# Causal mask for the attention row maxima moved from a TensorE mask matmul to a fused add-and-max reduction on VectorE

A Trainium2 kernel in raw Bass, reviewed for correctness before it was run.

## The reference

~~~python
import numpy as np
import jax
import jax.numpy as jnp
def _softmax(x, axis=-1):
    return jax.nn.softmax(x, axis=axis)
def _gelu(x):
    return jax.nn.gelu(x, approximate=True)
def _silu(x):
    return jax.nn.silu(x)
def _sigmoid(x):
    return jax.nn.sigmoid(x)
def _layernorm(x, axis=-1, eps=1e-05):
    m = jnp.mean(x, axis=axis, keepdims=True)
    v = jnp.var(x, axis=axis, keepdims=True)
    return (x - m) / jnp.sqrt(v + eps)
def _scatter_add(tgt, idx, src, axis=0):
    return tgt.at[idx].add(src)
def _segment_sum(src, seg, n):
    return jax.ops.segment_sum(src, seg, n)
kernel_name = 'mk_vit_tower_cls_d1_tok_img1024_r4_bb9454'
def setup_inputs(seed: int=0):
    np.random.seed(seed)
    _w = jnp.asarray
    def _rec_inputs():
        import jax
        import jax.numpy as jnp
        _rk = jax.random.key(seed)
        x = jax.random.uniform(jax.random.fold_in(_rk, 1), (32, 3, 256, 256), jnp.float32, 0.0, 1)
        cls_tok = 0.02 * jax.random.normal(jax.random.fold_in(_rk, 5), (1, 1, 256), jnp.float32)
        return (x, cls_tok)
    x, cls_tok = _rec_inputs()
    def _L0_tok_setup():
        import jax, jax.numpy as jnp
        import numpy as np
        _GRAY_W = (0.2989, 0.587, 0.114)
        key = jax.random.key(seed)
        x = jax.random.uniform(key, (32, 3, 256, 256), dtype=jnp.float32)
        sx = jnp.array([[-3.0, 0.0, 3.0], [-10.0, 0.0, 10.0], [-3.0, 0.0, 3.0]], dtype=jnp.float32)
        scharr = jnp.stack([sx, sx.T])[:, None, :, :]
        return {'x': x, 'scharr': scharr}
    _L0_tok_all = _L0_tok_setup()
    _L0_tok_in = {k: v for k, v in _L0_tok_all.items() if k in ('scharr',)}
    del _L0_tok_all
    def _L0_attn_setup():
        import math
        import jax, jax.numpy as jnp
        import numpy as np
        B, T, C, H = (4, 512, 256, 16)
        key = jax.random.key(seed)
        ks = jax.random.split(key, 5)
        s = 1.0 / math.sqrt(C)
        return {'x': jax.random.normal(ks[0], (B, T, C), jnp.float32), 'w_qkv': jax.random.normal(ks[1], (C, 3 * C), jnp.float32) * s, 'b_qkv': jax.random.normal(ks[2], (3 * C,), jnp.float32) * 0.01, 'w_out': jax.random.normal(ks[3], (C, C), jnp.float32) * s, 'b_out': jax.random.normal(ks[4], (C,), jnp.float32) * 0.01}
    _L0_attn_all = _L0_attn_setup()
    _L0_attn_in = {k: v for k, v in _L0_attn_all.items() if k in ('w_qkv', 'b_qkv', 'w_out', 'b_out')}
    del _L0_attn_all
    def _L0_ffn_setup():
        import jax, jax.numpy as jnp
        import numpy as np
        QMAX = 127.0
        def _ste_round(v):
            return v + jax.lax.stop_gradient(jnp.round(v) - v)
        def _act_fake_quant(x, clip_factor):
            scale = jax.nn.sigmoid(clip_factor) * jnp.max(jnp.abs(x)) / QMAX
            return jnp.clip(_ste_round(x / scale), -QMAX - 1.0, QMAX) * scale
        def _weight_fake_quant(w):
            scale = jnp.max(jnp.abs(w), axis=1, keepdims=True) / QMAX
            return jnp.clip(_ste_round(w / scale), -QMAX - 1.0, QMAX) * scale
        key = jax.random.key(seed)
        k1, k2, k3, k4 = jax.random.split(key, 4)
        B, S, H, I = (8, 2048, 256, 704)
        return {'x': jax.random.normal(k1, (B, S, H), dtype=jnp.float32), 'clip_x': jnp.full((1,), 4.0, dtype=jnp.float32), 'clip_down': jnp.full((1,), 4.0, dtype=jnp.float32), 'w_gate': jax.random.normal(k2, (I, H), dtype=jnp.float32) * 0.02, 'w_up': jax.random.normal(k3, (I, H), dtype=jnp.float32) * 0.02, 'w_down': jax.random.normal(k4, (H, I), dtype=jnp.float32) * 0.02}
    _L0_ffn_all = _L0_ffn_setup()
    _L0_ffn_in = {k: v for k, v in _L0_ffn_all.items() if k in ('clip_x', 'clip_down', 'w_gate', 'w_up', 'w_down')}
    del _L0_ffn_all
    return {'x': x, 'cls_tok': cls_tok, 'L0_tok_scharr': _L0_tok_in['scharr'], 'L0_attn_w_qkv': _L0_attn_in['w_qkv'], 'L0_attn_b_qkv': _L0_attn_in['b_qkv'], 'L0_attn_w_out': _L0_attn_in['w_out'], 'L0_attn_b_out': _L0_attn_in['b_out'], 'L0_ffn_clip_x': _L0_ffn_in['clip_x'], 'L0_ffn_clip_down': _L0_ffn_in['clip_down'], 'L0_ffn_w_gate': _L0_ffn_in['w_gate'], 'L0_ffn_w_up': _L0_ffn_in['w_up'], 'L0_ffn_w_down': _L0_ffn_in['w_down']}
def reference(x, cls_tok, L0_tok_scharr, L0_attn_w_qkv, L0_attn_b_qkv, L0_attn_w_out, L0_attn_b_out, L0_ffn_clip_x, L0_ffn_clip_down, L0_ffn_w_gate, L0_ffn_w_up, L0_ffn_w_down):
    import jax
    import jax.numpy as jnp
    def _L0_tok_ref(x, scharr):
        import jax, jax.numpy as jnp
        import numpy as np
        _GRAY_W = (0.2989, 0.587, 0.114)
        w = jnp.asarray(_GRAY_W, dtype=x.dtype)
        gray = jnp.einsum('bchw,c->bhw', x, w)[:, None]
        edges = jax.lax.conv_general_dilated(gray, scharr, window_strides=(1, 1), padding='SAME', dimension_numbers=('NCHW', 'OIHW', 'NCHW'))
        abs_edges = jnp.sqrt(jnp.square(edges))
        edge = abs_edges.sum(axis=1) / 2
        return edge
    def _L0_attn_ref(x, w_qkv, b_qkv, w_out, b_out):
        import math
        import jax, jax.numpy as jnp
        import numpy as np
        B, T, C, H = (4, 512, 256, 16)
        Bv, Tv, Cv = x.shape
        hd = Cv // H
        qkv = x @ w_qkv + b_qkv
        q, k, v = jnp.split(qkv, 3, axis=-1)
        def heads(t):
            return t.reshape(Bv, Tv, H, hd).transpose(0, 2, 1, 3)
        q, k, v = (heads(q), heads(k), heads(v))
        scale = 1.0 / math.sqrt(hd)
        att = jnp.einsum('bhqd,bhkd->bhqk', q, k) * scale
        causal = jnp.tril(jnp.ones((Tv, Tv), bool))
        att = jnp.where(causal[None, None], att, -jnp.inf)
        att = jax.nn.softmax(att, axis=-1)
        y = jnp.einsum('bhqk,bhkd->bhqd', att, v)
        y = y.transpose(0, 2, 1, 3).reshape(Bv, Tv, Cv)
        return y @ w_out + b_out
    def _L0_ffn_ref(x, clip_x, clip_down, w_gate, w_up, w_down):
        import jax, jax.numpy as jnp
        import numpy as np
        QMAX = 127.0
        def _ste_round(v):
            return v + jax.lax.stop_gradient(jnp.round(v) - v)
        def _act_fake_quant(x, clip_factor):
            scale = jax.nn.sigmoid(clip_factor) * jnp.max(jnp.abs(x)) / QMAX
            return jnp.clip(_ste_round(x / scale), -QMAX - 1.0, QMAX) * scale
        def _weight_fake_quant(w):
            scale = jnp.max(jnp.abs(w), axis=1, keepdims=True) / QMAX
            return jnp.clip(_ste_round(w / scale), -QMAX - 1.0, QMAX) * scale
        xq = _act_fake_quant(x, clip_x[0])
        gate = jnp.einsum('bsh,ih->bsi', xq, _weight_fake_quant(w_gate))
        up = jnp.einsum('bsh,ih->bsi', xq, _weight_fake_quant(w_up))
        h = _act_fake_quant(jax.nn.silu(gate) * up, clip_down[0])
        return jnp.einsum('bsi,hi->bsh', h, _weight_fake_quant(w_down))
    h = _L0_tok_ref(x, L0_tok_scharr)
    h = jnp.concatenate([jnp.broadcast_to(cls_tok, (h.shape[0], 1, h.shape[2])), h], axis=1)
    h = h + _L0_attn_ref(_layernorm(h, axis=-1), L0_attn_w_qkv, L0_attn_b_qkv, L0_attn_w_out, L0_attn_b_out)
    h = h + _L0_ffn_ref(_layernorm(h, axis=-1), L0_ffn_clip_x, L0_ffn_clip_down, L0_ffn_w_gate, L0_ffn_w_up, L0_ffn_w_down)
    return h
_drawn_inputs = setup_inputs
def setup_inputs(seed=0):
    import zlib
    import numpy as np
    out = dict(_drawn_inputs(seed))
    spreads = {}
    factors = {'L0_attn_b_qkv': 8.0,
     'L0_attn_b_out': 8.0,
     'L0_ffn_w_gate': 5.644,
     'L0_ffn_w_up': 5.587,
     'L0_ffn_w_down': 5.571}
    for name, (base, spread) in spreads.items():
        noise = np.random.default_rng([zlib.crc32(name.encode()), seed]).standard_normal(out[name].shape)
        drawn = base * np.exp(spread * noise) if base else spread * noise
        out[name] = jnp.asarray(drawn.astype(out[name].dtype))
    for name, factor in factors.items():
        out[name] = (out[name] * factor).astype(out[name].dtype)
    return out
~~~

## The kernel before

This version passed the check below.

Parts that the change does not touch are left out, as marked.

~~~python
import concourse.bass as bass
from concourse import mybir
from contextlib import ExitStack
import numpy as np
B, CH, IMG, D = 32, 3, 256, 256
T = IMG + 1
H, HD = 16, 16
I = 704
P = 128
QT = IMG // P
KC = D // P
KT = 3
KW = P
KFIRST = [0, KW, T - KW]
KEYS = [KW] * KT
Q0 = [0] + [KW * k - 1 for k in range(1, KT)]
QN = [IMG - q for q in Q0]
QAT = [sum(QN[:k]) for k in range(KT)]
QEND = QAT[-1] + QN[-1]
Q_SLOT, K_SLOT = (0, 1, 2, 0, 1, 0), (0, 0, 0, 1, 1, 2)
NS = len(Q_SLOT)
SR = NS * HD
S1, S0 = 0, T
SD = S0 + 1 - (S1 + P + 1)
GB, GR = 8, IMG // 8
GK = GR + 2
GRAY = (0.2989, 0.587, 0.114)
EPS = 1e-5
NEG = -1e30
QMAX = 127.0
MAGIC = 1.5 * 2.0 ** 23
IT = (I + P - 1) // P
IW = [min(P, I - P * k) for k in range(IT)]
TB = 512
NB = B * IMG // TB
C_ID, C_MS, C_SEL = 0, P, 2 * P
C_BAND = C_SEL + 2 * P
C_END = C_BAND + 3 * GR
def gst_row(dx, i):
    return GR * dx + i if i < GR else 3 * GR + 2 * dx + i - GR
def shape_constants():
    c = np.zeros((P, C_END), np.float32)
    p = np.arange(P)[:, None]
    c[:, C_ID:C_ID + P] = p == np.arange(P)
    c[:, C_MS:C_MS + P] = np.where(np.arange(P) > p, NEG, 0.0)
    for j in range(4):
        for g in range(4):
            first = C_SEL + P * (g // 2) + 32 * j + HD * (g % 2)
            c[4 * j + g, first:first + HD] = 1.0
    for dy in range(3):
        for dx in range(3):
            for r in range(GR):
                c[gst_row(dx, r + dy), C_BAND + GR * dy + r] = 1.0
    return c
def head_at(i):
    return 8 * (i % 2) + i // 2
def vit_tower(nc, x, cls_tok, scharr, w_qkv, b_qkv, w_out, b_out, clip_x, clip_down,
              w_gate, w_up, w_down, table, out):
    fp32, bf16 = mybir.dt.float32, mybir.dt.bfloat16
    ALU, ACT, AX = mybir.AluOpType, mybir.ActivationFunctionType, mybir.AxisListType
    gray_dram = nc.dram_tensor("gray_dram", [IMG + 2, IMG + 2], fp32, kind="Internal").ap()
    ctx = ExitStack()
    with ctx:
        def sb(name, shape, dt=fp32):
            return ctx.enter_context(nc.sbuf_tensor(name, shape, dt))
        def sem(name):
            return ctx.enter_context(nc.semaphore(name))
# ... lines 68 to 70 left out
        colmax = sb("colmax", [P, B * QT + 1])
        tab = sb("tab", [P, C_END])
        ident = tab[:, C_ID:C_ID + P]
        half = sb("half", [P, QT])
        one = sb("one", [P, P])
        crow = sb("crow", [1, 4, D])
# ... lines 77 to 82 left out
        kpart_ = sb("kpart", [P, 3 * KC * T], bf16)
        qpart_ = sb("qpart", [P, 3 * KC * IMG], bf16)
        kpart = kpart_[:, :].rearrange("p (s c t) -> p s c t", s=3, c=KC)
        qpart = qpart_[:, :].rearrange("p (s c t) -> p s c t", s=3, c=KC)
        wgT, wuT = [w[:, 0:KC * I].rearrange("p (c i) -> p c i", c=KC) for w in (kpart_, qpart_)]
        qst_ = sb("qst0", [P, H, IMG], bf16)
        qst = [qst_[0:SR + 2, :, :]]
        wdT = qst_[:, 0:IT, :]
        wsc = [sb("wg_sc", [P, IT]), sb("wu_sc", [P, IT]), sb("wd_sc", [P, KC])]
        winv = [sb("wg_inv", [P, IT]), sb("wu_inv", [P, IT]), sb("wd_inv", [P, KC])]
        sdiag = sb("sdiag", [P, KC, P])
        clip = sb("clip", [P, 2])
        attention = ctx.enter_context(ExitStack())
        def sb(name, shape, dt=fp32):
            return attention.enter_context(nc.sbuf_tensor(name, shape, dt))
        ident_b = sb("ident_b", [P, P], bf16)
        mask_s = sb("mask_s", [P, QT, P], bf16)
        wqkv = sb("wqkv", [P, KC, 3 * D])
        wop = sb("wop", [P, KC, D])
        bo_row = sb("bo_row", [P, D])
        bqk = sb("bqk", [P, 6])
        bq4 = sb("bq4", [P, KC])
        bv_row = sb("bv_row", [P, D])
        taps = sb("taps", [3 * GK, 2, 3])
        cw = sb("cw", [3 * GK, 2, GR])
        ccol = sb("ccol", [P, KC])
        kcls = sb("kcls", [P, 2, KC])
        vcls = sb("vcls", [1, D])
        vlast = sb("vlast", [1, D])
        cstat = sb("cstat", [1, 6 + 2])
        gray = sb("gray", [P, QT, IMG])
        gst = sb("gst", [3 * GK, GB, IMG])
# ... lines 115 to 119 left out
        st2 = sb("st2", [P, QT, 6])
        ag2 = sb("ag2", [P, QT, 2])
        ve2 = sb("ve2", [P, QT])
        passed = sb("passed", [P, QT])
        tick = sb("tick", [P, 4, QT])
        xhat = sb("xhat", [P, QT, D])
        x2 = sb("x2", [P, QT, D])
        wo = x2
        edge = sb("edge", [P, QT, D])
        xT = sb("xT", [P, KC, T])
        qr = sb("qr", [P, KC, IMG])
        kst = [sb(f"kst{i}", [SR + 2, H, T], bf16) for i in range(2)]
        qst.append(sb("qst1", [SR + 2, H, IMG], bf16))
        vaug = [sb(f"vaug{i}", [P, KT, H, 32]) for i in range(2)]
        mneg = sb("mneg", [P, QT, 2, 2, H // 2])
        mtop = sb("mtop", [P, 2, QT, H // 2], bf16)
        mpart = [sb(f"mpart{i}", [H, IMG], bf16) for i in range(2)]
        prob = sb("prob", [P, 2, 4, 512])
        yun = sb("yun", [P, 4, IMG])
        yn = sb("yn", [P, KC, IMG])
        den = sb("den", [H, IMG])
        def pb(name, shape):
            return attention.enter_context(nc.psum_tensor(name, shape, fp32))
        SX = pb("SX", [P, 2, 512])
        ST = pb("ST", [P, 2, 512])
        G = pb("G", [P, 2, 512])
        M = [pb(f"M{i}", [P, 512]) for i in range(2)]
        s_const = sem("s_const")
        s_wo = sem("s_wo")
        s_zero = sem("s_zero")
        s_init = sem("s_init")
        s_prep = sem("s_prep")
        s_bq4 = sem("s_bq4")
        s_cst = sem("s_cst")
# ... lines 154 to 178 left out
        s_done = sem("s_done")
        max_done = sem("max_done")
        mT_done = sem("mT_done")
        m_top, m_low = sem("m_top"), sem("m_low")
        msplit = sem("msplit")
        m_loaded = [sem(f"m_loaded{i}") for i in range(2)]
# ... lines 185 to 197 left out
        LN = 7
        XS = 4
# ... lines 200 to 212 left out
        LAST = 6
        HEAD, TAIL = 8, B - 2
# ... lines 215 to 229 left out
        TW = [(w, k) for w in range(2) for k in range(IT)] + [(2, k) for k in range(KC)]
        def w_ready(w, k):
            return w * (1 + 2 * 2 + 2 * IT) + (1 + 2 * 2 if w < 2 else 1 + 2) + 2 * (k + 1)
        W_READY = w_ready(2, KC - 1) + KC
        FIN = B + LAST - 1
        N_CONST, N_WO, N_INIT = 25, 10, 4 + 2 * (2 + KT - 1)
        block = attention.enter_context(nc.Block())
        @block.sync
        def _(sp):
            def const(dst, src, slow=False):
                sp.dma_start(dst, src, allow_slow_non_contiguous=slow).then_inc(s_const, 16)
            const(tab[:, :], table)
# ... lines 242 to 272 left out
            for col in (0, IMG + 1):
                for t in range(QT):
                    sp.dma_start(gray_dram[1 + P * t:1 + P * t + P, col:col + 1],
                                 zero[:, 0:1], allow_slow_non_contiguous=True).then_inc(s_zero, 16)
            sp.wait_ge(s_zero, 16 * 8)
            xv = x.rearrange("b c (t p) w -> b p c t w", p=P)
# ... lines 279 to 289 left out
            def step(n, par):
# ... lines 291 to 302 left out
                if valid(bW):
                    wait(sp, gray_saved, bW, 32, 32)
                    wait(sp, conv_done, bC, 2, 2)
                    for dx in range(3):
                        for row, k, at in ((0, GR, GR * dx), (GR, 2, 3 * GR + 2 * dx)):
                            src = bass.AP(gray_dram.tensor, dx + row * (IMG + 2),
                                          [[IMG + 2, k], [GR * (IMG + 2), GB], [1, IMG]])
                            sp.dma_start(gst[at:at + k, :, :], src).then_inc(gst_loaded, 16)
                max_rows(bS, par, 0)
                if valid(bS):
# ... lines 313 to 316 left out
                if valid(bP):
                    wait(sp, sT_done, bT, 8, 8)
                    wait(sp, k_low, bP, 1, 1)
                    for s, i in enumerate(K_SLOT):
                        sp.dma_start(kst[odd][s:SR:NS, :, :], kpart[:, i, :, :]).then_inc(kst_loaded[odd], 16)
                if valid(bT):
                    wait(sp, yun_ready, bT, 2, 2)
# ... lines 324 to 351 left out
        def _(pool):
# ... lines 353 to 361 left out
            for i in range(2):
                fill(vaug[i][:, :, :, :], 0.0)
                for k in range(KT - 1):
                    fill(vaug[i][:, k, :, HD:HD + 1], 1.0)
                fill(kst[i][SR:SR + 2, :, :], 1.0)
            pool.wait_ge(s_cst, 3)
            nc.gpsimd.tensor_tensor(cstat[:, 7:8], cstat[:, 7:8], half[0:1, 0:1], ALU.pow).then_inc(s_crs, 1)
            def select(b, g):
                if valid(b):
                    wait(pool, ticked, b - 1, 4, g + 1)
                    wait(pool, exp_done, b, 8, 2 * g + 2)
                    nc.gpsimd.tensor_tensor(tick[:, g, :], half[:, :], half[:, :], ALU.add).then_inc(ticked, 1)
                    p = prob[:, g % 2, :, 0:2 * IMG].rearrange("p j (k q) -> p j k q", k=2)[:, :, :, 0:P - 1]
                    nc.gpsimd.affine_select(p, p, [[0, 4], [-1, 2], [1, P - 1]], ALU.is_ge, 0.0, base=1,
                                            channel_multiplier=-1).then_inc(sel_done, 1)
            def step(n, par):
                bC, bP, bS, bT, bO = n - 2, n - 3, n - 4, n - 5, n - 6
                select(bT, 1)
                if valid(bS):
                    wait(pool, v_first, bS, 2, 1)
                    row = vcls[:, :].rearrange("p (h d) -> p h d", d=HD)
                    unit = one[0:1, 0:HD].rearrange("p (o d) -> p o d", o=1).broadcast_to([1, H, HD])
                    nc.gpsimd.tensor_tensor(vaug[par][0:1, 0, :, 0:HD], row, unit, ALU.mult).then_inc(v_ready, 1)
                if valid(bP):
                    wait(pool, kx_ready, bP, 4, 4)
# ... lines 387 to 398 left out
                if valid(bC):
                    wait(pool, ln1, bC, LN, LN)
                    wait(pool, xhat_done, bC - 1, 2, 2)
                    nc.gpsimd.tensor_tensor(rs1[:, :], ve1[:, :], half[:, :], ALU.pow).then_inc(rs1_done, 1)
                select(bT, 3)
                if valid(bP):
# ... lines 405 to 408 left out
                if valid(bO):
                    wait(pool, ln2, bO, LN, LN)
                    wait(pool, x2_step, bO - 1, XS, XS)
                    nc.gpsimd.tensor_tensor(rstd2[:, rows2(bO)], ve2[:, :], half[:, :], ALU.pow
                                            ).then_inc(rs2_done, 1)
                if valid(n):
                    wait(pool, gray_scaled, n, 3, 3)
                    wait(pool, gray_saved, n - 1, 32, 32)
                    src = lambda c: xin[par][:, c, :, :]
                    nc.gpsimd.tensor_tensor(gray[:, :, :], src(0), src(1), ALU.add).then_inc(gray_step, 1)
                    wait(pool, gray_step, n, 2, 1)
                    nc.gpsimd.tensor_tensor(gray[:, :, :], gray[:, :, :], src(2), ALU.add).then_inc(gray_step, 1)
            pipeline(pool, step)
        @block.scalar
        def _(act):
            act.wait_ge(s_const, 16 * N_CONST)
            nc.scalar.mul(bq4[:, :], bqk[:, 0:KC], HD ** -0.5).then_inc(s_bq4, 1)
            act.wait_ge(s_bq4, 1)
            act.wait_ge(s_prep, 11)
            def step(n, par):
                bC, bP, bS, bT = n - 2, n - 3, n - 4, n - 5
                def exponential(b, u):
                    if valid(b):
                        g = u // 2
                        wait(act, sT_done, b, 8, u + 1)
                        if u % 2 == 0:
                            if g >= 2:
                                wait(act, pv_done, b, 4, g - 1)
                            else:
                                wait(act, pv_done, b - 1, 4, 3 + g)
                        nc.scalar.activation(prob[:, g % 2, 2 * (u % 2):2 * (u % 2) + 2, 0:QEND],
                                             ST[:, :, 0:QEND], ACT.Exp).then_inc(exp_done, 1)
                def keys(m):
                    if valid(bP):
# ... lines 443 to 511 left out
            for i, (w, k) in enumerate(TW):
                act.wait_ge(w_pe, i + 1)
                if w < 2:
                    dst = (wgT, wuT)[w][:, :, P * k:P * k + IW[k]]
                    nc.scalar.activation(dst, SX[:, i % 2, 0:2 * P].rearrange("p (c i) -> p c i", c=KC)[:, :, 0:IW[k]],
                                         ACT.Copy, bias=-MAGIC).then_inc(w_copied, 1)
                else:
                    src = (SX, ST)[k]
                    nc.scalar.activation(wdT[:, 0:4, P * k:P * k + P],
                                         src[:, 0, :].rearrange("p (i o) -> p i o", o=P), ACT.Copy, bias=-MAGIC)
                    nc.scalar.activation(wdT[:, 4, P * k:P * k + P], src[:, 1, 0:P], ACT.Copy, bias=-MAGIC)
                    nc.scalar.activation(wdT[0:IW[-1], 5, P * k:P * k + P], src[0:IW[-1], 1, P:2 * P],
                                         ACT.Copy, bias=-MAGIC).then_inc(w_copied, 1)
        @block.vector
        def _(dve):
            dve.wait_ge(s_const, 16 * N_CONST)
            dve.wait_ge(s_init, N_INIT)
            wqk_raw = habs[:, :, :, :].rearrange("p t f w -> p t (f w)")
            for c in range(KC):
                for m in range(2 * KC):
                    last = nc.vector.tensor_copy(
                        wqkv[:, c, P * m:P * m + P].rearrange("p (d h) -> p d h", d=HD),
                        wqk_raw[:, c, P * m:P * m + P].rearrange("p (h d) -> p d h", d=HD))
            last.then_inc(s_prep, 1)
            nc.vector.tensor_copy(ident_b[:, :], ident).then_inc(s_prep, 1)
            for t in range(QT):
                nc.vector.tensor_copy(mask_s[:, t, :], tab[:, C_MS:C_MS + P]).then_inc(s_prep, 1)
            for f in range(2):
                for dy in range(3):
                    band = tab[0:3 * GK, C_BAND + GR * dy:C_BAND + GR * dy + GR]
                    dve.wait_ge(s_prep, 4 + 3 * f + dy)
                    if dy == 0:
                        nc.vector.tensor_scalar(cw[:, f, :], band, taps[:, f, dy:dy + 1], None, ALU.mult
                                                ).then_inc(s_prep, 1)
                    else:
                        nc.vector.scalar_tensor_tensor(cw[:, f, :], band, taps[:, f, dy:dy + 1], cw[:, f, :],
                                                       ALU.mult, ALU.add).then_inc(s_prep, 1)
            nc.vector.bn_stats(cstat[:, 0:6], crow[:, 0, :]).then_inc(s_cst, 1)
            dve.wait_ge(s_cst, 1)
            nc.vector.bn_aggr(cstat[:, 6:8], cstat[:, 0:6]).then_inc(s_cst, 1)
            dve.wait_ge(s_cst, 2)
            nc.vector.tensor_scalar(cstat[:, 7:8], cstat[:, 7:8], EPS, None, ALU.add).then_inc(s_cst, 1)
            dve.wait_ge(s_crs, 1)
            nc.vector.tensor_scalar(crow[:, 1, :], crow[:, 0, :], cstat[:, 6:7], cstat[:, 7:8],
                                    ALU.subtract, ALU.mult).then_inc(s_cst, 1)
            dve.wait_ge(s_cpe, 1)
            nc.vector.tensor_copy(xT[:, :, 0], G[:, 0, 0:KC]).then_inc(s_cst, 1)
            dve.wait_ge(s_cpe, 2)
            nc.vector.tensor_tensor(ccol[:, :], G[:, 0, 4:4 + KC], bqk[:, 2 * KC:3 * KC], ALU.add).then_inc(s_cst, 1)
            nc.vector.tensor_tensor(kcls[:, 0, :], G[:, 0, 8:8 + KC], bqk[:, KC:2 * KC], ALU.add).then_inc(s_kcls, 1)
            nc.vector.tensor_tensor(vcls[:, :], G[0:1, 1, D:2 * D], bv_row[0:1, :], ALU.add).then_inc(s_kcls, 1)
            dve.wait_ge(s_kcls, 2)
            nc.vector.tensor_copy(kpart[:, 0, :, 0], kcls[:, 0, :]).then_inc(s_kcls, 1)
# ... lines 565 to 569 left out
            nc.vector.tensor_tensor(kpart[:, 2, :, 0], kcls[:, 1, :], kpart[:, 1, :, 0], ALU.subtract
                                    ).then_inc(s_prep, 1)
            dve.wait_ge(s_cpe, 3)
            nc.vector.tensor_tensor(crow[:, 3, :], G[0:1, 1, 0:D], crow[:, 2, :], ALU.add).then_inc(s_cst, 1)
            dve.wait_ge(s_cst, 7)
            nc.vector.tensor_tensor(crow[:, 3, :], crow[:, 3, :], crow[:, 0, :], ALU.add).then_inc(s_cst, 1)
            dve.wait_ge(s_cst, 8)
            nc.vector.bn_stats(cstat[:, 0:6], crow[:, 3, :]).then_inc(s_cst, 1)
            dve.wait_ge(s_cst, 9)
            nc.vector.bn_aggr(cstat[:, 6:8], cstat[:, 0:6]).then_inc(s_cst, 4)
            def maxima(b, u):
                if valid(b):
                    wait(dve, s_done, b, 8, u + 1)
                    if u == 0:
                        wait(dve, mT_done, b - 1, 2, 2)
                    at = slice(2 * (u % 4), 2 * (u % 4) + 2)
                    nc.vector.tensor_reduce(mneg[:, 0, u // 4, 0, at], SX[:, :, S0:S0 + P + 1], AX.X, ALU.max,
                                            negate=True)
                    nc.vector.tensor_reduce(mneg[:, 1, u // 4, 0, at], SX[:, :, S1:S1 + T], AX.X, ALU.max,
                                            negate=True).then_inc(max_done, 1)
                    if u % 4 == 3:
                        m = mneg[:, :, u // 4, 0, :]
                        wait(dve, max_done, b, 8, u + 1)
                        nc.vector.tensor_copy(mtop[:, u // 4, :, :], m).then_inc(m_top, 1)
                        wait(dve, m_top, b, 2, u // 4 + 1)
                        nc.vector.tensor_tensor(mneg[:, :, u // 4, 1, :], m, mtop[:, u // 4, :, :], ALU.subtract
                                                ).then_inc(m_low, 1)
            def split(b, half_):
                if valid(b):
                    wait(dve, mT_done, b, 2, half_ + 1)
                    wait(dve, m_loaded[half_], b - 1, 32, 32)
                    nc.vector.tensor_copy(mpart[half_][:, :], M[1][0:H, 0:IMG]).then_inc(msplit, 1)
            bo2 = bo_row[:, :].rearrange("p (o d) -> p o d", o=1).broadcast_to([P, QT, D])
            def stats(b, rows, s, st, ag, var, ve, free, bias=None):
                wait(dve, s, b, LN, 1)
                if bias is None:
                    nc.vector.tensor_copy(passed[:, :], half[:, :])
                for t in range(QT):
                    nc.vector.bn_stats(st[:, t, :], rows(t)).then_inc(s, 1)
                wait(dve, s, b, LN, 3)
                if bias is not None:
                    nc.vector.tensor_tensor(h2[:, rows2(b), :], edge[:, :, :], bias, ALU.add)
                else:
                    nc.vector.tensor_copy(passed[:, :], half[:, :])
                for t in range(QT):
                    nc.vector.bn_aggr(ag(t), st[:, t, :]).then_inc(s, 1)
                wait(dve, s, b, LN, 5)
                free()
                nc.vector.tensor_scalar(ve[:, :], var, EPS, None, ALU.add).then_inc(s, 2)
            w_steps = [0]
            def go(ins):
# ... lines 621 to 623 left out
            def quantise(w):
                n = IT - 1 if w < 2 else KC
                if w < 2:
                    nc.vector.tensor_reduce(wsc[w][0:IW[-1], n:n + 1], wraw[w][0:IW[-1], n, :], AX.X, ALU.max,
                                            apply_absolute_value=True)
                go(nc.vector.tensor_reduce(wsc[w][:, 0:n], wraw[w][:, 0:n, :], AX.X, ALU.max,
                                                   apply_absolute_value=True))
                tiles = [(slice(0, P), slice(0, n))] + ([(slice(0, IW[-1]), slice(n, n + 1))] if w < 2 else [])
                for ps, ks in tiles:
                    go(nc.vector.tensor_scalar(wsc[w][ps, ks], wsc[w][ps, ks], 1 / QMAX, None, ALU.mult))
                    go(nc.vector.reciprocal(winv[w][ps, ks], wsc[w][ps, ks]))
                for k in range(n + (w < 2)):
                    r = slice(0, IW[k] if w < 2 else P)
                    go(nc.vector.tensor_scalar(wraw[w][r, k, :], wraw[w][r, k, :], winv[w][r, k:k + 1],
                                                       MAGIC, ALU.mult, ALU.add))
                    go(nc.vector.tensor_scalar(wraw[w][r, k, :], wraw[w][r, k, :], MAGIC + QMAX,
                                                       MAGIC - QMAX - 1, ALU.min, ALU.max))
                if w == 2:
                    for k in range(KC):
                        go(nc.vector.tensor_scalar(sdiag[:, k, :], ident, wsc[2][:, k:k + 1], None, ALU.mult))
            def step(n, par):
                bC, bP, bS, bT, bO = n - 2, n - 3, n - 4, n - 5, n - 6
# ... lines 646 to 665 left out
                if valid(bC):
                    wait(dve, abs_done, bC, 2, 2)
                    wait(dve, xhat_done, bC - 1, 2, 2)
                    nc.vector.tensor_tensor(edge[:, :, :], habs[:, :, 0, :], habs[:, :, 1, :], ALU.add
                                            ).then_inc(ln1, 1)
                    stats(bC, lambda t: edge[:, t, :], ln1, st1, lambda t: ag1[:, t, :], ag1[:, :, 1], ve1, lambda: wait(dve, rs1_done, bC - 1, 1, 1), bo2)
                split(bS, 0)
                maxima(bS, 4)
                if valid(bC):
                    wait(dve, rs1_done, bC, 1, 1)
                    wait(dve, xT_done, bC - 1, 1, 1)
                    for t in range(QT):
                        nc.vector.tensor_scalar(xhat[:, t, :], edge[:, t, :], ag1[:, t, 0:1], rs1[:, t:t + 1],
                                                ALU.subtract, ALU.mult).then_inc(xhat_done, 1)
                maxima(bS, 5)
                if valid(bO):
                    wait(dve, out_done, bO, 1, 1)
                    nc.vector.tensor_tensor(h2[:, rows2(bO), :], h2[:, rows2(bO), :],
                                            M[0][:, :].rearrange("p (t d) -> p t d", t=QT), ALU.add
                                            ).then_inc(ln2, 1)
                maxima(bS, 6)
# ... lines 687 to 689 left out
                if valid(bP):
# ... lines 691 to 693 left out
                    wait2(dve, v_placed, bP - 1, par, 16)
                    nc.vector.tensor_tensor(vlast[:, :], M[1][0:1, 0:D], bv_row[0:1, :], ALU.add).then_inc(v_last, 1)
                    for k in range(QT):
                        nc.vector.tensor_tensor(va[:, k, :, 0:HD],
                                                M[1][:, D * k:D * k + D].rearrange("p (h d) -> p h d", d=HD),
                                                bv_row[:, :].rearrange("p (h d) -> p h d", d=HD), ALU.add
                                                ).then_inc(v_first, 1)
                maxima(bS, 7)
                if valid(bO):
                    wait(dve, rs2_done, bO, 1, 1)
                    for t in range(QT):
                        nc.vector.tensor_scalar(x2[:, t, :], h2[:, row_of(bO, t), :].rearrange("p o d -> p (o d)"),
                                                ag2[:, t, 0:1], rstd2[:, row_of(bO, t)],
                                                ALU.subtract, ALU.mult).then_inc(x2_step, 1)
                    wait(dve, x2_step, bO, XS, 2)
                    nc.vector.tensor_reduce(colmax[:, rows2(bO)], x2[:, :, :], AX.X, ALU.max,
                                            apply_absolute_value=True)
                    nc.vector.tensor_copy(mean2[:, rows2(bO)], ag2[:, :, 0]).then_inc(x2_step, 2)
                if isinstance(n, int) and n == FIN - 1:
                    dve.wait_ge(w_loaded, 16 * 7)
                    quantise(0)
            pipeline(dve, step)
        @block.tensor
        def _(pe):
            mm = nc.tensor.matmul
            pe.wait_ge(s_const, 16 * N_CONST)
            pe.wait_ge(s_wo, 16 * N_WO)
            pe.wait_ge(s_init, N_INIT)
            pe.wait_ge(s_prep, 10)
            pe.wait_ge(s_cst, 4)
            for c in range(KC):
                last = mm(G[:, 0, c:c + 1], crow[:, 1, P * c:P * c + P], one[0:1, 0:1], start=True, stop=True)
            last.then_inc(s_cpe, 1)
            pe.wait_ge(s_cst, 5)
            for m in range(KC):
                for c in range(KC):
                    mm(G[:, 0, 4 + m:5 + m], wqkv[:, c, 2 * D + P * m:2 * D + P * m + P], xT[:, c, 0:1],
                       start=c == 0, stop=c == KC - 1)
            for m in range(KC):
                for c in range(KC):
                    mm(G[:, 0, 8 + m:9 + m], wqkv[:, c, D + P * m:D + P * m + P], xT[:, c, 0:1],
                       start=c == 0, stop=c == KC - 1)
            for c in range(KC):
                last = mm(G[0:1, 1, D:2 * D], xT[:, c, 0:1], wqkv[:, c, 2 * D:3 * D], start=c == 0, stop=c == KC - 1)
            last.then_inc(s_cpe, 1)
            pe.wait_ge(s_cst, 6)
            pe.wait_ge(s_kcls, 2)
            for m in range(KC):
                last = mm(G[0:1, 1, 0:D], ccol[:, m:m + 1], wo[:, m, :], start=m == 0, stop=m == KC - 1)
            last.then_inc(s_cpe, 1)
            pe.wait_ge(s_cst, 8)
            pe.wait_ge(s_prep, 11)
            def turn(tiles):
                for i in tiles:
                    w, k = TW[i]
                    pe.wait_ge(w_step, w_ready(w, k))
                    if i >= 2:
                        pe.wait_ge(w_copied, i - 1)
                    if w < 2:
                        for c in range(KC):
                            last = nc.tensor.transpose(SX[:, i % 2, P * c:P * c + IW[k]],
                                                       wraw[w][0:IW[k], k, P * c:P * c + P], ident[0:IW[k], 0:IW[k]])
                    else:
                        if k == 0:
                            pe.wait_ge(w_copied, i)
                        for j in range(IT):
                            last = nc.tensor.transpose((SX, ST)[k][0:IW[j], j // 4, P * (j % 4):P * (j % 4) + P],
                                                       wraw[w][:, k, P * j:P * j + IW[j]], ident)
                    last.then_inc(w_pe, 1)
            def step(n, par):
                bC, bP, bS, bT, bO = n - 2, n - 3, n - 4, n - 5, n - 6
                odd = 1 - par
                ends = isinstance(n, int)
                def scores(u):
                    if valid(bS):
                        if u >= 1:
                            wait(pe, max_done, bS, 8, u)
                        else:
                            wait(pe, max_done, bS - 1, 8, 8)
                            wait2(pe, kst_loaded, bS, par, 96)
                            wait2(pe, qst_loaded, bS, par, 96)
                        for r in range(2):
                            for t, at, k in ((1, S1, T), (0, S0, P + 1)):
                                mm(SX[:, r, at:at + k], qst[par][0:SR, 2 * u + r, P * t:P * t + P],
                                   kst[par][0:SR, 2 * u + r, 0:k], start=t == 1, stop=False)
                            o = SX[:, r, S1 + P + 1:S1 + P + 1 + 2 * SD].rearrange("p (t k) -> p t k", t=2)[:, :, 0:P]
                            last = mm(o, ident_b[:, :], mask_s[:, :, :], start=False, stop=True)
                        last.then_inc(s_done, 1)
                def scores_t(b, par_, u):
                    if valid(b):
                        if u >= 1:
                            wait(pe, exp_done, b, 8, u)
                        else:
                            wait(pe, exp_done, b - 1, 8, 8)
                        if u % 4 == 0:
                            wait(pe, m_loaded[u // 4], b, 32, 32)
                        for r in range(2):
                            i = 2 * u + r
                            for k in range(KT):
                                last = mm(ST[0:KEYS[k], r, QAT[k]:QAT[k] + QN[k]],
                                          kst[par_][:, i, KFIRST[k]:KFIRST[k] + KEYS[k]], qst[par_][:, i, Q0[k]:IMG],
                                          start=True, stop=True)
                        last.then_inc(sT_done, 1)
                def outputs(b, par_, g):
                    if valid(b):
# ... lines 799 to 807 left out
                        for k in range(KT):
                            for j in range(4):
                                o = G[32 * j:32 * j + 32, g // 2, IMG * (g % 2) + Q0[k]:IMG * (g % 2) + IMG]
                                last = mm(o, vaug[par_][0:KEYS[k], k, head_at(4 * g + j), :],
                                          prob[0:KEYS[k], g % 2, j, QAT[k]:QAT[k] + QN[k]],
                                          start=k == 0, stop=k == KT - 1)
                        last.then_inc(pv_done, 1)
                def edges(t):
                    if valid(bC):
# ... lines 817 to 826 left out
                        for f in range(2):
                            for j in range(4):
                                last = mm(M[1][32 * j:32 * j + 32, IMG * f:IMG * f + IMG], cw[:, f, :],
                                          gst[:, 4 * t + j, :], start=True, stop=True)
                        last.then_inc(conv_done, 1)
                def keys(m):
# ... lines 833 to 948 left out
        def sb(name, shape, dt=fp32):
            return ctx.enter_context(nc.sbuf_tensor(name, shape, dt))
        h_dram = nc.dram_tensor("h_dram", [NB, P, IT, TB], fp32, kind="Internal").ap()
        TT = TB // P
        NR = NB - 4
# ... lines 954 to 961 left out
        NC = B
# ... lines 963 to 975 left out
        XP = ctx.enter_context(nc.psum_tensor("XP", [P, 2, 512], fp32))
        GU = [ctx.enter_context(nc.psum_tensor(f"GU{i}", [P, 2, 512], fp32)) for i in range(3)]
# ... lines 978 to 1057 left out
        def _(pool):
            pool.wait_ge(c_step, 5)
            nc.gpsimd.tensor_tensor(cst2[:, 7:8], cst2[:, 7:8], half[0:NC, 0:1], ALU.pow).then_inc(c_pool, 1)
            pool.wait_ge(c_step, 9)
            nc.gpsimd.partition_all_reduce(gmx[:, 0:1], amx[:, 0:1], P, bass.bass_isa.ReduceOp.max).then_inc(c_pool, 1)
            pool.wait_ge(c_step, 17)
            nc.gpsimd.partition_all_reduce(gmx[:, 1:2], amx[:, 1:2], P, bass.bass_isa.ReduceOp.max).then_inc(c_pool, 1)
            def add(n, par):
                if on(n - 2):
                    b = at2(n - 2)
                    waitb(pool, oscaled, n - 2, 2, 2)
                    o = oy[par][:, :, :].rearrange("p t d -> p (t d)")
                    rows = slice(b * TT * D, (b + 1) * TT * D) if isinstance(b, int) else \
                        bass.ds(b * (TT * D), TT * D)
                    nc.gpsimd.tensor_tensor(o, o, h2f[:, rows], ALU.add).then_inc(oy_ready, 1)
            pipe2(pool, add)
        @block.scalar
# ... lines 1075 to 1124 left out
        def _(dve):
# ... lines 1126 to 1171 left out
            def first(n, par):
                b = n - 2
                if on(b):
                    h = h_of(b, par)
                    for k in range(IT):
# ... lines 1177 to 1182 left out
                        nc.vector.tensor_tensor(h[0:IW[k], k, :], silu[0:IW[k], k % 2, :],
                                                GU[k % 3][0:IW[k], 1, :], ALU.mult).then_inc(prod_done, 1)
                if on(n):
                    waitb(dve, xnorm, n, TT, TT)
                    nc.vector.tensor_scalar(xn[par][:, :, :], xn[par][:, :, :], ainv[:, 0:1], MAGIC,
                                            ALU.mult, ALU.add).then_inc(xquant, 1)
                    waitb(dve, xquant, n, 2, 1)
                    nc.vector.tensor_scalar(xn[par][:, :, :], xn[par][:, :, :], MAGIC + QMAX, MAGIC - QMAX - 1,
                                            ALU.min, ALU.max).then_inc(xquant, 1)
                if on(b):
                    waitb(dve, prod_done, b, IT, IT)
# ... lines 1194 to 1196 left out
                    nc.vector.tensor_reduce(pmax[:, at, 0:IT - 1], h[:, 0:IT - 1, :], AX.X,
                                            ALU.max, apply_absolute_value=True).then_inc(pmax_done, 1)
            pipe(dve, first)
            dve.wait_ge(pmax_done, NB)
# ... lines 1201 to 1223 left out
            def second(n, par):
# ... lines 1225 to 1240 left out
                if on(m):
# ... lines 1242 to 1245 left out
                    for i in range(2):
                        waitb(dve, down_done, m, 2, i + 1)
                        nc.vector.tensor_tensor(oy[par][:, 2 * i:2 * i + 2, :],
                                                GU[i][:, par, :].rearrange("p (t d) -> p t d", t=2),
                                                sd_row2[:, :, :], ALU.mult).then_inc(oscaled, 1)
            sd_row2 = sd_row[:, :].rearrange("p (o d) -> p o d", o=1).broadcast_to([P, 2, D])
            pipe2(dve, second)
        @block.tensor
        def _(pe):
            mm = nc.tensor.matmul
            mm(GU[2][0:NC, 0, 0:D], one[0:1, 0:NC], crow[0:1, 3, :], start=True, stop=True).then_inc(c_pe, 1)
            for k in range(KC):
                last = mm(GU[2][:, 1, P * k:P * k + P], one[:, :], sdiag[:, k, :], start=True, stop=True)
# ... lines 1259 to 1310 left out
def kernel(x, cls_tok, L0_tok_scharr, L0_attn_w_qkv, L0_attn_b_qkv, L0_attn_w_out, L0_attn_b_out,
# ... lines 1312 to 1319 left out
    args = [nc.dram_tensor(name, a.shape, mybir.dt.from_np(a.dtype), kind="ExternalInput").ap()
            for name, a in arrays.items()]
    result = nc.dram_tensor("result", (B, T, D), mybir.dt.float32, kind="ExternalOutput").ap()
# ... lines 1323 to 1325 left out
~~~

## The change

The row maxima that stabilise the softmax used to come from scores to which TensorE had added a causal mask through an identity matmul. The change drops that matmul, so TensorE writes plain scores. VectorE then adds an fp32 mask and takes the maximum in one fused instruction per head and query tile. A short negation afterwards supplies the same negated maxima as before, and the setup and `m_top` semaphore counts are renumbered to match.

~~~diff
--- before.py
+++ after.py
@@ -94,10 +94,11 @@
         clip = sb("clip", [P, 2])
         attention = ctx.enter_context(ExitStack())
         def sb(name, shape, dt=fp32):
             return attention.enter_context(nc.sbuf_tensor(name, shape, dt))
-        ident_b = sb("ident_b", [P, P], bf16)
-        mask_s = sb("mask_s", [P, QT, P], bf16)
+        mask_s = sb("mask_s", [P, T])
+        seen = sb("seen", [P, 2, QT])
+        shown = sb("shown", [P, 2, 2, T], bf16)
         wqkv = sb("wqkv", [P, KC, 3 * D])
         wop = sb("wop", [P, KC, D])
         bo_row = sb("bo_row", [P, D])
         bqk = sb("bqk", [P, 6])
@@ -131,8 +132,9 @@
         kst = [sb(f"kst{i}", [SR + 2, H, T], bf16) for i in range(2)]
         qst.append(sb("qst1", [SR + 2, H, IMG], bf16))
         vaug = [sb(f"vaug{i}", [P, KT, H, 32]) for i in range(2)]
         mneg = sb("mneg", [P, QT, 2, 2, H // 2])
+        mmax = sb("mmax", [P, QT, 2, H // 2])
         mtop = sb("mtop", [P, 2, QT, H // 2], bf16)
         mpart = [sb(f"mpart{i}", [H, IMG], bf16) for i in range(2)]
         prob = sb("prob", [P, 2, 4, 512])
         yun = sb("yun", [P, 4, IMG])
@@ -423,9 +425,9 @@
         def _(act):
             act.wait_ge(s_const, 16 * N_CONST)
             nc.scalar.mul(bq4[:, :], bqk[:, 0:KC], HD ** -0.5).then_inc(s_bq4, 1)
             act.wait_ge(s_bq4, 1)
-            act.wait_ge(s_prep, 11)
+            act.wait_ge(s_prep, 10)
             def step(n, par):
                 bC, bP, bS, bT = n - 2, n - 3, n - 4, n - 5
                 def exponential(b, u):
                     if valid(b):
@@ -532,15 +534,14 @@
                     last = nc.vector.tensor_copy(
                         wqkv[:, c, P * m:P * m + P].rearrange("p (d h) -> p d h", d=HD),
                         wqk_raw[:, c, P * m:P * m + P].rearrange("p (h d) -> p d h", d=HD))
             last.then_inc(s_prep, 1)
-            nc.vector.tensor_copy(ident_b[:, :], ident).then_inc(s_prep, 1)
-            for t in range(QT):
-                nc.vector.tensor_copy(mask_s[:, t, :], tab[:, C_MS:C_MS + P]).then_inc(s_prep, 1)
+            nc.vector.memset(mask_s[:, 0:P + 1], 0.0).then_inc(s_prep, 1)
+            nc.vector.tensor_copy(mask_s[:, P + 1:T], tab[:, C_MS:C_MS + P]).then_inc(s_prep, 1)
             for f in range(2):
                 for dy in range(3):
                     band = tab[0:3 * GK, C_BAND + GR * dy:C_BAND + GR * dy + GR]
-                    dve.wait_ge(s_prep, 4 + 3 * f + dy)
+                    dve.wait_ge(s_prep, 3 + 3 * f + dy)
                     if dy == 0:
                         nc.vector.tensor_scalar(cw[:, f, :], band, taps[:, f, dy:dy + 1], None, ALU.mult
                                                 ).then_inc(s_prep, 1)
                     else:
@@ -581,18 +582,23 @@
                 if valid(b):
                     wait(dve, s_done, b, 8, u + 1)
                     if u == 0:
                         wait(dve, mT_done, b - 1, 2, 2)
-                    at = slice(2 * (u % 4), 2 * (u % 4) + 2)
-                    nc.vector.tensor_reduce(mneg[:, 0, u // 4, 0, at], SX[:, :, S0:S0 + P + 1], AX.X, ALU.max,
-                                            negate=True)
-                    nc.vector.tensor_reduce(mneg[:, 1, u // 4, 0, at], SX[:, :, S1:S1 + T], AX.X, ALU.max,
-                                            negate=True).then_inc(max_done, 1)
+                    nc.vector.tensor_copy(seen[:, u % 2, :], half[:, :])
+                    for r in range(2):
+                        i = 2 * (u % 4) + r
+                        for t, at, k in ((0, S0, P + 1), (1, S1, T)):
+                            last = nc.vector.tensor_tensor_reduce(
+                                shown[:, r, t, 0:k], SX[:, r, at:at + k], mask_s[:, T - k:T], 1.0, NEG,
+                                ALU.add, ALU.max, mmax[:, t, u // 4, i:i + 1])
+                    last.then_inc(max_done, 1)
                     if u % 4 == 3:
                         m = mneg[:, :, u // 4, 0, :]
                         wait(dve, max_done, b, 8, u + 1)
+                        nc.vector.tensor_scalar(m, mmax[:, :, u // 4, :], -1.0, None, ALU.mult).then_inc(m_top, 1)
+                        wait(dve, m_top, b, 4, 2 * (u // 4) + 1)
                         nc.vector.tensor_copy(mtop[:, u // 4, :, :], m).then_inc(m_top, 1)
-                        wait(dve, m_top, b, 2, u // 4 + 1)
+                        wait(dve, m_top, b, 4, 2 * (u // 4) + 2)
                         nc.vector.tensor_tensor(mneg[:, :, u // 4, 1, :], m, mtop[:, u // 4, :, :], ALU.subtract
                                                 ).then_inc(m_low, 1)
             def split(b, half_):
                 if valid(b):
@@ -718,9 +724,9 @@
             mm = nc.tensor.matmul
             pe.wait_ge(s_const, 16 * N_CONST)
             pe.wait_ge(s_wo, 16 * N_WO)
             pe.wait_ge(s_init, N_INIT)
-            pe.wait_ge(s_prep, 10)
+            pe.wait_ge(s_prep, 9)
             pe.wait_ge(s_cst, 4)
             for c in range(KC):
                 last = mm(G[:, 0, c:c + 1], crow[:, 1, P * c:P * c + P], one[0:1, 0:1], start=True, stop=True)
             last.then_inc(s_cpe, 1)
@@ -741,9 +747,9 @@
             for m in range(KC):
                 last = mm(G[0:1, 1, 0:D], ccol[:, m:m + 1], wo[:, m, :], start=m == 0, stop=m == KC - 1)
             last.then_inc(s_cpe, 1)
             pe.wait_ge(s_cst, 8)
-            pe.wait_ge(s_prep, 11)
+            pe.wait_ge(s_prep, 10)
             def turn(tiles):
                 for i in tiles:
                     w, k = TW[i]
                     pe.wait_ge(w_step, w_ready(w, k))
@@ -773,12 +779,10 @@
                             wait2(pe, kst_loaded, bS, par, 96)
                             wait2(pe, qst_loaded, bS, par, 96)
                         for r in range(2):
                             for t, at, k in ((1, S1, T), (0, S0, P + 1)):
-                                mm(SX[:, r, at:at + k], qst[par][0:SR, 2 * u + r, P * t:P * t + P],
-                                   kst[par][0:SR, 2 * u + r, 0:k], start=t == 1, stop=False)
-                            o = SX[:, r, S1 + P + 1:S1 + P + 1 + 2 * SD].rearrange("p (t k) -> p t k", t=2)[:, :, 0:P]
-                            last = mm(o, ident_b[:, :], mask_s[:, :, :], start=False, stop=True)
+                                last = mm(SX[:, r, at:at + k], qst[par][0:SR, 2 * u + r, P * t:P * t + P],
+                                          kst[par][0:SR, 2 * u + r, 0:k], start=True, stop=True)
                         last.then_inc(s_done, 1)
                 def scores_t(b, par_, u):
                     if valid(b):
                         if u >= 1:
~~~

## The check

The check is the build for the chip, then a run in the instruction-level simulator with its race detector on. The run must end, and the outputs must be finite and agree with the reference within bounds. The ways it can end:

A. it passes
B. a data race: two accesses to the same memory (SBUF, PSUM or DRAM) that nothing orders, a PSUM bank conflict among them
C. a semaphore race: a wait that different increments can meet, or an increment or clear that is not ordered with a wait and can change what the wait sees
D. deadlock or hang: instructions wait on each other for ever, whether the build finds the cycle, the simulator stops, or the run times out
E. NaN or inf turns up in an output or on the way
F. wrong values: finite, but they differ from the reference by more than the check allows
G. a read of memory that was never written or still holds another tile's data, or an access out of bounds
H. the build refuses the kernel: no space, an operand or instruction that the hardware rules do not allow, or a check of the builder such as low-precision accumulation
I. the chip stops the program with an error

## The review, before the run

**Mask geometry.** `mask_s` is 257 wide: zeros in 0..128, then the triangle from `tab` in 129..256.
- For t=1, k=257, so the slice is the whole row. Keys 0..128 are visible and the triangle covers the rest.
- For t=0, k=129 and `T - k` = 128, so the slice is one zero followed by the triangle.
- Both match the columns the old matmul masked (129..256 and 258..385).

**PSUM.** Each bank of `SX` now gets two matmuls with `start=True, stop=True`, at columns 0..256 and 257..385. The Trainium skill's page "PSUM — Partial Sum Buffer" says such a start clears status bits over the bank and leaves the data. Nothing accumulates later, so the first result survives. `ST` already does this with three matmuls per bank. `maxima` never reads columns 386 and up.

**`SX` reuse.** `last.then_inc(max_done, 1)` sits on the fourth reduction, and `scores(u)` waits for `max_done` ≥ 8b+u. `s_done` sits on the last of the four matmuls. No PE write overlaps a DVE read.

**New buffers.**
- `maxima(u)` waits for `s_done`, which PE raises only after seeing `max_done` for u-1. Successive writes to `seen` and `shown` are therefore ordered through PE, across blocks too.
- The four reductions of one trip write disjoint parts of `shown` and disjoint elements of `mmax`.
- `mmax` is read after `wait(dve, max_done, b, 8, u + 1)`. The `m_top` waits order that read before the next block's writes.
- `mneg` is now written only at u=3 and u=7, still after the `mT_done` wait at u=0.

**Counts.**
- `s_prep`: 1 (wqkv), 2 (memset), 3 (mask copy), then six `cw` steps waiting 3..8 and ending at 9, then `kpart` makes 10. PE waits 9 then 10, and ACT waits 10. The wait for 3 also orders the mask before its first DVE read.
- `m_top`: four per block. The waits are 4b+1 and 4b+2 at u=3, and 4b+3 and 4b+4 at u=7. All increments and all visible waits are on DVE. The consumer of `mneg` should need only `m_low`, whose count is unchanged.
- A hidden wait that still expects `s_prep` 11 would hang, but no visible chain needs one.

**Operands.**
- One input is in PSUM and one in SBUF, which the hardware allows.
- All three tensors are [P, k], and `mmax[:, t, u // 4, i:i + 1]` is [P, 1].
- The output `shown` is bf16, while the maximum goes to fp32 `mmax`. The reduction is a max, so a guard on low-precision sums has little to object to.
- `seen` copies `half`, which is initialised before the loop.

**Space.** Per partition the change removes 768 bytes and adds 1028 + 16 + 2056 + 128 = 3228, a net gain of about 2.5 KB. The visible tensors, plus guesses for the hidden ones (`h2` 64 KiB, `xin` 12 KiB), come to roughly 201 KB before the change. The limit is about 213 KB. It should fit if the raw FFN weights share existing buffers. Adding them separately would have overflowed the version that passed.

**Numerics.** The init of -1e30 is below any score, and key 0 is always visible, so each maximum is finite. The softmax is invariant to the shift, and the same `mneg` enters numerator and denominator. Even a maximum rounded to bf16 would be harmless. -1e30 is representable in bf16, and `shown` is never read.

**Least trust.** The place is the positional call to `tensor_tensor_reduce`, `1.0, NEG, ALU.add, ALU.max, mmax[...]`. It is an instruction the visible kernel did not use before. Its argument order, its mixed output dtypes and its lowering cannot be confirmed from the code. The order does agree with `tensor_scalar` and `scalar_tensor_tensor`, which put scalars before ops. Next is a stale hidden use of `ident_b` or `s_prep`.

Chances: A 0.75, B 0.04, C 0.01, D 0.03, E 0.01, F 0.04, G 0.01, H 0.10, I 0.01.

Forecast: A

## The result

The version passed the check. It also gave the right result on a Trainium2 chip.

## An earlier try

An earlier version of this change failed with a data race:

~~~text
RaceCondition: Single-core race (core 0)
WRITE(shown) without proper synchronization with prior op WRITE(shown) which is DVE instruction #54, but this WRITE is only synchronized with DVE instructions through #50.
Prior Instruction I-2376 : DVE TENSOR_TENSOR_REDUCE_ADD_MAX wait:S[s_done]>=1 out=[dt.bfloat16@shown_set:[[514, 128], [1, 129]], dt.float32@mmax_set:[[32, 128], [1, 1]]] in=[dt.float32@SX_set+257:[[1024, 128], [1, 129]], dt.float32@mask_s_set+128:[[257, 128], [1, 129]], -1000000000000000000000000000000, 1] isa_opcode=174 verify=True op_name=TENSOR_TENSOR_REDUCE_ADD_MAX rd1_en=True subdim=0 shape=CustomDveShape.TTSS imm2=0.0 row=1 perf_max=0 stateful=False 
Current Instruction I-2377 : DVE TENSOR_TENSOR_REDUCE_ADD_MAX out=[dt.bfloat16@shown_set:[[514, 128], [1, 257]], dt.float32@mmax_set+16:[[32, 128], [1, 1]]] in=[dt.float32@SX_set:[[1024, 128], [1, 257]], dt.float32@mask_s_set:[[257, 128], [1, 257]], -1000000000000000000000000000000, 1] isa_opcode=174 verify=True op_name=TENSOR_TENSOR_REDUCE_ADD_MAX rd1_en=True subdim=0 shape=CustomDveShape.TTSS imm2=0.0 row=1 perf_max=0 stateful=False 
~~~

From that version to this one:

~~~diff
--- before.py
+++ after.py
@@ -90,19 +90,20 @@
         wdT = qst_[:, 0:IT, :]
         wsc = [sb("wg_sc", [P, IT]), sb("wu_sc", [P, IT]), sb("wd_sc", [P, KC])]
         winv = [sb("wg_inv", [P, IT]), sb("wu_inv", [P, IT]), sb("wd_inv", [P, KC])]
         sdiag = sb("sdiag", [P, KC, P])
         clip = sb("clip", [P, 2])
         attention = ctx.enter_context(ExitStack())
         def sb(name, shape, dt=fp32):
             return attention.enter_context(nc.sbuf_tensor(name, shape, dt))
         mask_s = sb("mask_s", [P, T])
-        shown = sb("shown", [P, 2, T], bf16)
+        seen = sb("seen", [P, 2, QT])
+        shown = sb("shown", [P, 2, 2, T], bf16)
         wqkv = sb("wqkv", [P, KC, 3 * D])
         wop = sb("wop", [P, KC, D])
         bo_row = sb("bo_row", [P, D])
         bqk = sb("bqk", [P, 6])
         bq4 = sb("bq4", [P, KC])
         bv_row = sb("bv_row", [P, D])
         taps = sb("taps", [3 * GK, 2, 3])
         cw = sb("cw", [3 * GK, 2, GR])
         ccol = sb("ccol", [P, KC])
@@ -576,23 +577,24 @@
             dve.wait_ge(s_cst, 8)
             nc.vector.bn_stats(cstat[:, 0:6], crow[:, 3, :]).then_inc(s_cst, 1)
             dve.wait_ge(s_cst, 9)
             nc.vector.bn_aggr(cstat[:, 6:8], cstat[:, 0:6]).then_inc(s_cst, 4)
             def maxima(b, u):
                 if valid(b):
                     wait(dve, s_done, b, 8, u + 1)
                     if u == 0:
                         wait(dve, mT_done, b - 1, 2, 2)
+                    nc.vector.tensor_copy(seen[:, u % 2, :], half[:, :])
                     for r in range(2):
                         i = 2 * (u % 4) + r
                         for t, at, k in ((0, S0, P + 1), (1, S1, T)):
                             last = nc.vector.tensor_tensor_reduce(
-                                shown[:, r, 0:k], SX[:, r, at:at + k], mask_s[:, T - k:T], 1.0, NEG,
+                                shown[:, r, t, 0:k], SX[:, r, at:at + k], mask_s[:, T - k:T], 1.0, NEG,
                                 ALU.add, ALU.max, mmax[:, t, u // 4, i:i + 1])
                     last.then_inc(max_done, 1)
                     if u % 4 == 3:
                         m = mneg[:, :, u // 4, 0, :]
                         wait(dve, max_done, b, 8, u + 1)
                         nc.vector.tensor_scalar(m, mmax[:, :, u // 4, :], -1.0, None, ALU.mult).then_inc(m_top, 1)
                         wait(dve, m_top, b, 4, 2 * (u // 4) + 1)
                         nc.vector.tensor_copy(mtop[:, u // 4, :, :], m).then_inc(m_top, 1)
                         wait(dve, m_top, b, 4, 2 * (u // 4) + 2)
~~~

## Which parts matter

Each of these was run through the same check:

- the change without its part at lines 593 to 722 (from `nc.vector.tensor_copy(mtop[:, u // 4, :, :], m).then_inc(m_top, 1)`) of the kernel before: deadlocked ("DeadlockException: Deadlock detected! / simulate(): machine quiescent with 18 timeline(s) still parked — deadlock: /   core 0 I-104: parked on SemWait { wait: SyncWait { sync_type: semaphore, id: 113, ant_name: Some("gray_step"), wait_mode: sem_ge_imm, wait_value: Some(2), wait_reg: None }, receive_overhead_ns: 0 }")

## Why

**The scratch output `shown`.** This is the place the earlier try decides. There `shown` was `[P, 2, T]`, and both query tiles of one `r` wrote `shown[:, r, 0:k]`.

The race report shows the overlap. I-2376 waits for `s_done` ≥ 1, reads `SX` at +257 (`S0`) and writes `mmax` at offset 0. That is u=0, r=0, t=0 of the first block. I-2377 reads `SX` at 0 (`S1`) and writes `mmax` at +16, which is t=1 of the same `r`. Both write `shown` from offset 0, for 129 and 257 elements, so 129 columns coincide.

Both instructions run on VectorE, one after the other. The detector still refused them, because no wait stood between them. No printed line reads `shown`, so the overlap alone was the fault, not a wrong value.

The passing version writes `shown[:, r, t, 0:k]`. The four reductions of a trip now have four separate regions.

**`shown` from trip to trip.** The same four regions are written again at u+1. The order runs through TensorE:
- The fourth reduction carries `last.then_inc(max_done, 1)`.
- TensorE waits `wait(pe, max_done, bS, 8, u)` before its next scores, or for all eight of block `bS - 1` when u=0.
- VectorE then waits for `s_done`.

The same loop keeps TensorE from overwriting `SX` while VectorE reads it. Incrementing `max_done` on an earlier reduction would uncover the later ones (not run).

**`mmax` and `mneg`.** Each reduction writes its own element of `mmax`. The negation reads it after `wait(dve, max_done, b, 8, u + 1)`. `m_top` now rises four per block, and its waits are 4b+1, 4b+2, 4b+3 and 4b+4.

If the second wait had stayed at `2, u // 4 + 1` with the negation in place, it would ask for 1 at u=3 of block 0. The negation alone meets that, so `mtop` could be read before its copy was ordered (not run by itself).

**`s_prep`.** Setup makes 1 + 1 + 1 + 6 = 9 increments, and the tenth sits on the `kpart` subtraction. In VectorE's code, `dve.wait_ge(s_cpe, 1)` stands after the ninth increment and before the tenth. In TensorE's code, the first `s_prep` wait stands before the matmuls whose last one raises `s_cpe`.

With that wait at 9, TensorE goes on. The run without lines 593 to 722 restores 10 there. TensorE then waits for VectorE's tenth increment, while VectorE waits for TensorE's first `s_cpe`. This reading comes from the code. The tool prints only one of 18 parked timelines, a wait for `gray_step`. The Pool step that raises it waits on `gray_scaled`, whose producer is in lines left out. ScalarE also stands at `act.wait_ge(s_prep, 10)`.

By this reading VectorE and TensorE stop in setup, so that run says nothing about the `m_top` part of the same piece. Whether the piece also holds the inserted negation, which sits just before line 593, is not certain, but the hang does not depend on it.

**Numbers.** `mask_s[:, T - k:T]` gives 129 zeros and the triangle for t=1, and one zero and the triangle for t=0. These are the columns the old matmul masked. Both score matmuls use `start=True, stop=True` on disjoint columns of a bank, and nothing accumulates later.

**Not settled.** The purpose of `nc.vector.tensor_copy(seen[:, u % 2, :], half[:, :])` is open. It came in together with the split of `shown`, no printed line reads `seen`, and no run leaves it out alone: the earlier try lacks both it and the split. The reported overlap needs only the split. The copy does make an ordinary instruction the first one after the `s_done` wait.

## On a chip

This version also gave the right result on a Trainium2 chip, so the fused reduction and its order held there in the run reported. Nothing shown says what the earlier, overlapping `shown` would do on a chip, or whether the `seen` copy matters there. The Trainium skill's page "VectorE: DVE Perf Modes" warns that consecutive Vector instructions with no semaphore between them can read stale data, so the waits on `max_done` and `m_top` before each dependent read are needed there too.

## The review in hindsight

The forecast was right. The step that decided it was "The four reductions of one trip write disjoint parts of `shown` and disjoint elements of `mmax`", together with the trip-to-trip order through TensorE. The earlier try failed exactly where the first half of that sentence would have been false.

The `s_prep` recount, with its "PE waits 9 then 10, and ACT waits 10", covers the value that the run with a part left out restores.

Two weaknesses are real. The review put its least trust in the positional call to `tensor_tensor_reduce`. The earlier try's report shows that call built into an add-then-max instruction with -1e30 and 1 as its scalars. The fragile point was the throwaway output beside it. The review also ordered the writes to `seen` without asking what the copy is for, a question the code does not answer.

## What to carry to other kernels

When a fused reduction must also write an elementwise output that nobody reads, treat that scratch as a real buffer. Two back-to-back writes to it on one engine were reported as a race because no wait stood between them. Give each write between two waits its own region, and show what orders the reuse on the next trip.

When setup increments are added or removed, recount every wait on that semaphore on every engine. A wait left one too high in front of the work that enables the last increment can hang the kernel.
